# A change to a kernel

A Trainium2 kernel in raw Bass. Each change is traced through the code before it is run; then its result is given, and at the end why.

## The inputs

From the reference program:

~~~python
kernel_name = 'mk_seq_preln_d4_jaxref_r8_4e0b3b'
~~~

The reference program's inputs, by name, type and shape:

~~~text
L0_attn_x: float32 [16, 512, 128]
L0_attn_qkv_w: float32 [128, 384]
L0_attn_qkv_b: float32 [384]
L0_attn_out_w: float32 [128, 128]
L0_attn_out_b: float32 [128]
L0_attn_norm1_w: float32 [128]
L0_attn_norm2_w: float32 [128]
L0_attn_mlp_w1: float32 [128, 512]
L0_attn_mlp_b1: float32 [512]
L0_attn_mlp_w2: float32 [512, 128]
L0_attn_mlp_b2: float32 [128]
L0_ffn_W_r: float32 [128, 128]
L0_ffn_W_k: float32 [128, 128]
L0_ffn_W_v: float32 [128, 128]
L0_ffn_mu_r: float32 [128]
L0_ffn_mu_k: float32 [128]
L1_attn_Wq: float32 [128, 16, 64]
L1_attn_Wkv_down: float32 [128, 32]
L1_attn_Wk_up: float32 [32, 16, 64]
L1_attn_Wv_up: float32 [32, 16, 64]
L1_attn_Wout: float32 [16, 64, 128]
L1_ffn_router_w0: float32 [128, 32]
L1_ffn_wg0: float32 [32, 128, 64]
L1_ffn_wu0: float32 [32, 128, 64]
L1_ffn_wd0: float32 [32, 64, 128]
L1_ffn_router_w1: float32 [128, 32]
L1_ffn_wg1: float32 [32, 128, 64]
L1_ffn_wu1: float32 [32, 128, 64]
L1_ffn_wd1: float32 [32, 64, 128]
L2_attn_Wq: float32 [128, 128]
L2_attn_bq: float32 [128]
L2_attn_Wk: float32 [128, 128]
L2_attn_bk: float32 [128]
L2_attn_Wv: float32 [128, 128]
L2_attn_bv: float32 [128]
L2_attn_Wo: float32 [128, 128]
L2_attn_bo: float32 [128]
L2_ffn_router_w: float32 [8, 128]
L2_ffn_expert_weights: float32 [8, 128, 128]
L3_attn_norm_w: float32 [128]
L3_attn_in_proj_w: float32 [772, 128]
L3_attn_conv_w: float32 [512, 4]
L3_attn_conv_b: float32 [512]
L3_attn_dt_bias: float32 [4]
L3_attn_A_log: float32 [4]
L3_attn_D_param: float32 [4]
L3_attn_gate_w: float32 [256]
L3_attn_out_proj_w: float32 [128, 256]
L3_ffn_gamma1: float32 [128]
L3_ffn_Wq: float32 [128, 128]
L3_ffn_bq: float32 [128]
L3_ffn_Wdown: float32 [128, 64]
L3_ffn_bdown: float32 [64]
L3_ffn_Wup: float32 [64, 256]
L3_ffn_bup: float32 [256]
L3_ffn_Wo: float32 [128, 128]
L3_ffn_bo: float32 [128]
L3_ffn_gamma2: float32 [128]
L3_ffn_Wg: float32 [128, 8]
L3_ffn_bg: float32 [8]
L3_ffn_We: float32 [8, 128, 128]
~~~

## The kernel

This version passes the check below. Parts that the changes do not touch are left out, as marked.

~~~python
from contextlib import ExitStack
import numpy as np
import concourse.bass as bass
from concourse import mybir
ALU = mybir.AluOpType
ACT = mybir.ActivationFunctionType
AX = mybir.AxisListType.X
F32 = mybir.dt.float32
BF16 = mybir.dt.bfloat16
U32 = mybir.dt.uint32
I32 = mybir.dt.int32
SEQS, T, D = 16, 512, 128
TAPS = 4
PAD = TAPS - 1
P = 128
NT = T // P
PAIR = (0, 1)
H = 16
DH = D // H
HG = 4
LAT = 32
HD1 = 64
NE1, HID = 32, 64
# ... lines 24 to 27 left out
GROUPS, CHOICES = 2, 2
SLOTS_OF_SEQ = CHOICES * NT * GROUPS
BLOCK = 2 * P
BLOCKS = SEQS * T * CHOICES // BLOCK + NE1
REGION = BLOCK + SEQS * T
# ... lines 33 to 38 left out
def program(nc, dram, x_in, out, sorted_x, sorted_y, kept_x, routes, returns, starts):
    with ExitStack() as ctx:
        def sb(name, shape, dt=F32):
            return ctx.enter_context(nc.sbuf_tensor(name, shape, dt))
        def pair_sb(name, shape, dt=F32):
            return [sb(f"{name}{q}", shape, dt) for q in PAIR]
        resident = [name for name in dram if name not in SETUP_ONLY + EXPERTS_ONLY]
        W = {name: sb("w_" + name, list(dram[name].shape), dram[name].dtype)[:] for name in resident}
# ... lines 47 to 52 left out
        X = pair_sb("x", [P, NT, D])
        A = pair_sb("a", [P, NT, D])
        B = pair_sb("b", [P, NT, D])
        HR = pair_sb("hres", [P, NT, D])
        F = pair_sb("f", [P, PAD + T])
        VA = pair_sb("va", [P, NT * H * (DH + 1) + 24])
# ... lines 59 to 62 left out
        VE = pair_sb("ve", [P, NT])
        arena = pair_sb("arena", [P, 7168])
        ring = sb("ring", [P, 6, T])
# ... lines 66 to 76 stand in the diff
            v = arena[q][:, at:at + n]
            names = " ".join("abc"[:len(shape)])
            kw = {k: s for k, s in zip("abc", shape)}
            return v.rearrange(f"p ({names}) -> p {names}", **kw) if len(shape) > 1 else v
        twin = [ctx.enter_context(nc.psum_tensor(f"twin{i}", [P, 2, 512], F32)) for i in range(4)]
        bank = [twin[i // 2][:, i % 2] for i in range(8)]
        def pb(q, b):
            return bank[4 * q + b]
        def pb3(q, b, n=4):
            return bank[4 * q + b].rearrange("p (t d) -> p t d", t=n)
        at = 0
# ... lines 88 to 98 left out
        setup = {name: ctx.enter_context(nc.semaphore(name)) for name in ("weights_loaded", "absorbed", "exp_a", "zeros",
                                                                          "fronts_clear")}
        loaded_first = [name for name in dram if name not in EXPERTS_ONLY]
        with nc.Block() as block:
            @block.sync
            def _(sp):
                for name in loaded_first:
                    sp.dma_start(W[name], dram[name]).then_inc(setup["weights_loaded"], 16)
                sp.wait_ge(setup["weights_loaded"], 16 * len(loaded_first))
# ... lines 108 to 115 stand in the diff
            @block.tensor
            def _(pe):
                pe.wait_ge(setup["weights_loaded"], 16 * len(loaded_first))
# ... lines 119 to 127 left out
                last.then_inc(setup["absorbed"], 1)
            @block.vector
            def _(dve):
                dve.wait_ge(setup["absorbed"], 1)
# ... lines 132 to 134 left out
                for j in range(HG):
                    of_head = slice(LAT * j, LAT * (j + 1))
# ... lines 137 to 140 left out
                dve.wait_ge(setup["exp_a"], 1)
                dve.tensor_scalar(neg_a[:], neg_a[:], -1.0, None, ALU.mult)
            @block.scalar
# ... lines 144 to 163 stand in the diff
        at_lat = [cut(q, 2048, T) for q in PAIR]
        at_lv = [cut(q, 2560, NT, LAT) for q in PAIR]
# ... lines 166 to 172 left out
        at_q4 = [cut(q, 2048, HG, T) for q in PAIR]
        at_va = [cut(q, 4096, NT, H * (DH + 1) + 24) for q in PAIR]
# ... lines 175 to 181 stand in the diff
        mo_m8 = [cut(q, 512, 8, 8) for q in PAIR]
        mo_i8 = [cut(q, 576, 8, 8) for q in PAIR]
# ... lines 184 to 222 left out
        ident, ident_b = W["ident"], W["ident_b"]
# ... lines 224 to 234 left out
        def send_rows(pool, sg):
            for q in PAIR:
                for n in range(SLOTS_OF_SEQ):
                    r = n % (NT * GROUPS)
                    pool.indirect_dma_start(sorted_x[r % GROUPS],
                                            bass.IndirectOffsetOnAxis(ap=slot_of[:, q, n:n + 1], axis=0),
                                            normed[q][:, r // GROUPS], None).then_inc(sg["m_sent"], 16)
# ... lines 242 to 247 left out
        for first, last in PARTS:
            if first == L1_EXPERTS + 1:
                sg = Signals()
                with nc.Block(no_gpsimd_drain=True) as block:
                    @block.sync
                    def _(sp):
                        for g in range(GROUPS):
                            sp.dma_start(ex_wd[g], dram["mo_wd2"][:, g]).then_inc(sg["e_wd"], 16)
                        sp.dma_start(ex_routes, routes.rearrange("b q p c -> p (b q) c")).then_inc(sg["e_routes"], 16)
# ... lines 257 to 263 stand in the diff
                        sp.wait_ge(setup["fronts_clear"], 16 * GROUPS)
                        of_block = [sp.alloc_register(f"start_of_block{i}") for i in range(4)]
                        for u in range(UNITS + STORE_LAG):
                            v = u - STORE_LAG
                            if v >= 0:
                                sp.wait_ge(sg["e_y"], v + 1)
# ... lines 270 to 272 left out
                            if u < UNITS:
                                sp.load(of_block, start_row[0:1, 4 * u:4 * (u + 1)])
                                if u >= AHEAD:
                                    sp.wait_ge(sg["e_turn"], u - AHEAD + 1)
                                for g in range(GROUPS):
                                    at = sp.snap(of_block[g], min_val=0, max_val=NE1 * REGION - BLOCK)
                                    rows = sorted_x[g][bass.ds(at, BLOCK)]
# ... lines 280 to 370 left out
                        def done(ins):
                            chain[0] += 1
                            ins.then_inc(sg["dve_order"], 1)
                            dve.wait_ge(sg["dve_order"], chain[0])
# ... lines 375 to 441 left out
            with nc.Fori(0, SEQS // 2) as pair:
                sg = Signals()
                with nc.Block(no_gpsimd_drain=True) as block:
# ... lines 445 to 560 left out
                    def _(dve):
# ... lines 562 to 564 left out
                        def done(ins):
                            chain[0] += 1
                            ins.then_inc(sg["dve_order"], 1)
                            dve.wait_ge(sg["dve_order"], chain[0])
# ... lines 569 to 613 left out
                            def divide(c):
                                if not 0 <= c < QUARTETS:
                                    return
                                q, g = divmod(c, HG)
                                dve.wait_ge(sg[tag + "_inverse"], c + 1)
                                if tag == "l1":
                                    dve.wait_ge(sg["l1_values"], 3 * (c + 1))
                                    dve.tensor_tensor(at_y[q][g], bank[6], at_inv[tag], ALU.mult).then_inc(sg["l1_y"], 1)
                                else:
                                    dve.tensor_tensor(at_y[q][g], at_y[q][g], at_inv[tag], ALU.mult).then_inc(sg["l2_y"], 1)
# ... lines 624 to 638 left out
                        def l0_attention():
# ... lines 640 to 647 left out
                            for q in PAIR:
                                dve.memset(l0_st[q][:, :, :, H * (DH + 1):], 0.0)
                                for half in range(2):
                                    dve.wait_ge(sg["l0_kv_mm"], 2 * q + half + 1)
                                    kv = pb3(q, 2 + half, 2)
                                    bias = W["l0_bkv"].unsqueeze(1)
# ... lines 654 to 661 left out
                                for t in range(NT):
                                    for s in range(2):
                                        i = dve.tensor_scalar(l0_kcs[q][:, t, s], B[q][:, t], 0.0,
                                                              W["l0_cs_tok"][:, s, t:t + 1], ALU.max, ALU.mult)
                                i.then_inc(sg["l0_kcs"], 1)
# ... lines 667 to 708 stand in the diff
                                dve.wait_ge(sg["l0_out_mm"], q + 1)
                                done(dve.tensor_tensor(HR[q][:], HR[q][:], pb3(q, 1), ALU.add))
                                rms_stats(q, HR[q][:], B[q][:])
# ... lines 712 to 850 left out
                        def l2_attention():
                            for q in PAIR:
                                add_experts(q)
                                layernorm_stats(q)
# ... lines 855 to 863 stand in the diff
                                va = at_va[q][:, :, 0:H * (DH + 1)].rearrange("p t (h c) -> p t h c", h=H)
                                dve.tensor_tensor(va[:, :, :, 0:DH], pb3(q, 2).rearrange("p t (h c) -> p t h c", h=H),
                                                  W["l2_bv"].rearrange("p (h c) -> p h c", h=H).unsqueeze(1).broadcast_to(
                                                      [P, NT, H, DH]), ALU.add).then_inc(sg["l2_v"], 1)
# ... lines 868 to 1108 left out
                    def _(act):
                        top = [0]
                        def to_f(q, wait, n, ready, scale=1.0, b=0):
                            act.wait_ge(sg[wait], n)
                            act.activation(F[q][:, PAD:], pb(q, b), ACT.Copy, scale=scale).then_inc(sg[ready], 1)
                        def twin_attention(tag, beside):
                            act.preload_act_table_set("natural_log_exp_and_others")
                            def exponents(c, u):
# ... lines 1117 to 1119 left out
                                n = STEPS_OF * c + u
                                act.wait_ge(sg[tag + "_scores_t"], n + 1)
                                if n >= len(at_pt[tag]):
# ... lines 1123 to 1129 stand in the diff
                                q, g = divmod(c, HG)
                                act.wait_ge(sg["l2_values"], 3 * (c + 1))
                                act.activation(at_y[q][g], bank[6], ACT.Copy).then_inc(sg["l2_taken"], 1)
                            def invert(c):
                                if not 0 <= c < QUARTETS:
                                    return
                                act.wait_ge(sg[tag + "_sums"], c + 1)
                                if c >= 1:
                                    act.wait_ge(sg[tag + "_y"], c)
                                act.activation(at_inv[tag], bank[7], ACT.Ln).then_inc(sg[tag + "_log"], 1)
                                act.wait_ge(sg[tag + "_log"], c + 1)
                                act.activation(at_inv[tag], at_inv[tag], ACT.Exp, scale=-1.0).then_inc(sg[tag + "_inverse"], 1)
# ... lines 1142 to 1159 left out
                        def top2_exp(q, ex, w):
                            top[0] += 1
                            act.wait_ge(sg["top_shift"], top[0])
                            act.activation(ex, ex, ACT.Exp)
                            act.activation(w, w, ACT.Exp).then_inc(sg["top_exp"], 1)
# ... lines 1165 to 1189 stand in the diff
                                for m in range(4):
                                    act.wait_ge(sg["l0_up_mm"], 4 * q + m + 1)
                                    act.activation(l0_gelu[q][:, m], pb(q, 2 + m % 2), ACT.Gelu_apprx_tanh,
                                                   bias=W["l0_b1"][:, m:m + 1]).then_inc(sg["l0_gelu"], 1)
                        def l0_channel_mix():
                            for q in PAIR:
                                to_f(q, "c_turn", q + 1, "c_f")
                            for q in PAIR:
                                act.wait_ge(sg["c_k_mm"], q + 1)
                                act.activation(l0_gelu[q][:, 0], pb(q, 2), ACT.Relu).then_inc(sg["c_relu"], 1)
                            for q in PAIR:
                                act.wait_ge(sg["c_r_mm"], q + 1)
                                act.activation(B[q][:], pb3(q, 3), ACT.Tanh, scale=0.5).then_inc(sg["c_tanh"], 1)
                        def l1_attention():
                            def take_turned(q):
                                act.wait_ge(sg["l1_turn"], q + 1)
                                act.activation(F[q][:, PAD:], bank[6 + q], ACT.Copy).then_inc(sg["l1_f"], 1)
                            def take_queries(n):
                                act.wait_ge(sg["l1_q_mm"], n + 1)
                                act.activation(at_q[n // HG][:, n % HG], bank[QUERY_BANK[n]], ACT.Copy,
                                               scale=HD1 ** -0.5).then_inc(sg["l1_q"], 1)
# ... lines 1211 to 1288 left out
                        def l3_ffn():
                            for q in PAIR:
                                to_f(q, "f_turn", q + 1, "f_f", W["l3f_g1"][:, 0:1])
                            for q in PAIR:
                                act.wait_ge(sg["f_down_mm"], q + 1)
                                act.activation(ht_dt[q][0:64], pb(q, 0)[0:64], ACT.Identity,
                                               bias=W["l3f_bd"][0:64, 0:1]).then_inc(sg["f_dt"], 1)
# ... lines 1296 to 1298 left out
                            for q in PAIR:
# ... lines 1300 to 1302 left out
                                act.activation(mo_lg[q][:, 0:NT, 0:NE2], mo_lg[q][:, 0:NT, 0:NE2],
                                               ACT.Exp).then_inc(sg["f_gexp"], 1)
# ... lines 1305 to 1309 left out
                    def _(pe):
                        def turn(q, src, wait, n, ready, b=0):
                            pe.wait_ge(sg[wait], n)
                            for t in range(NT):
                                i = pe.transpose(pb(q, b)[:, t * P:(t + 1) * P], src[:, t], ident)
                            i.then_inc(sg[ready], 1)
                        def tokens_by(q, b, w, width):
# ... lines 1317 to 1329 stand in the diff
                                n = SLOT[kind, c, u]
                                if n >= 3:
# ... lines 1332 to 1334 left out
                                    else:
                                        pe.wait_ge(sg[tag + "_exp"], STEPS_OF * c0 + u0 + 1)
                                return twin[n % 3]
                            def rows_of(j):
                                return slice(LAT * j, LAT * (j + 1))
                            def scores(c, u):
                                if not 0 <= c < QUARTETS:
                                    return
                                if tag == "l2" and u == 0:
                                    pe.wait_ge(sg[f"l2_rows{c // HG}{c % HG}"], 16 * 2 * HG)
                                if tag == "l1" and u == 0:
                                    pe.wait_ge(sg["l1_q"], c + 1)
                                    pe.wait_ge(sg["l1_lat"], c // HG + 1)
                                if (tag, c, u) == ("l1", 0, 2):
                                    pe.wait_ge(sg["l1_lv"], 1)
                                if (tag, c, u) == ("l1", 0, 4):
                                    pe.wait_ge(sg["l1_q"], 4)
                                keys, queries = row_sets(c)
                                s = slot("scores", c, u)
                                at = 0
                                for i in TILES_OF[u // 2]:
                                    w = P * (i + 1)
                                    for e in range(2):
                                        r = rows_of(2 * (u % 2) + e)
                                        last = pe.matmul(s[:, e, at:at + w], queries[r, P * i:P * (i + 1)], keys[r, 0:w],
                                                         start=(at == 0), stop=True, skip_group_check=True)
                                    at += w
                                last.then_inc(sg[tag + "_scores"], 1)
# ... lines 1363 to 1411 left out
                            def values(c, b):
                                if not 0 <= c < QUARTETS:
                                    return
                                q, g = divmod(c, HG)
                                pe.wait_ge(sg[tag + "_masked"], STEPS_OF * c + 2 * b + 2)
                                if b == 0 and c >= 1:
                                    pe.wait_ge(sg["l1_y" if tag == "l1" else "l2_taken"], c)
                                if (tag, c, b) == ("l1", 0, 0):
                                    pe.wait_ge(sg["l1_q"], QUARTETS)
                                weigh(c, b, 6, lambda m, j: of_value(q, m, HG * g + j)).then_inc(sg[tag + "_values"], 1)
# ... lines 1422 to 1446 left out
                            for c in range(-2, QUARTETS + 1):
                                for u in range(STEPS_OF):
# ... lines 1449 to 1472 left out
                                    elif u == 4:
                                        values(c, 0)
                        def l0_attention():
                            for q in PAIR:
# ... lines 1477 to 1485 stand in the diff
                                        t = 2 * half + u
                                        i = pe.matmul(pb(q, 2 + half)[:, u * 2 * D:(u + 1) * 2 * D],
# ... lines 1488 to 1552 stand in the diff
                                    for j in range(HG):
                                        i = pe.matmul(pb3(q, 1)[:, t], l0_y[q][j][:, t * P:(t + 1) * P],
                                                      W["l0_wo4"][:, j], start=(j == 0), stop=(j == HG - 1),
                                                      skip_group_check=True)
# ... lines 1557 to 1566 left out
                            for q in PAIR:
                                pe.wait_ge(sg["l0_gelu"], 4 * (q + 1))
                                for t in range(NT):
                                    for m in range(4):
                                        i = pe.matmul(pb3(q, 1)[:, t], l0_gelu[q][:, m, t * P:(t + 1) * P],
                                                      W["l0_w2"][:, m], start=(m == 0), stop=(m == 3),
                                                      skip_group_check=True)
# ... lines 1574 to 1857 left out
                        for layer in (l0_attention, l0_channel_mix, l1_attention, l1_route, l2_attention, l2_moe,
                                      l3_mamba, l3_ffn)[first:last]:
# ... lines 1860 to 1865 stand in the diff
WIDTH = tuple(sum(T - P * m for m in keys) for keys in KEYS_OF)
QUERY_BANK = (5, 6, 7, 6, 6, 7, 6, 6)
# ... lines 1868 to 1876 left out
def tables():
    f4 = np.float32
# ... lines 1879 to 1889 left out
    c["mask_row"] = np.concatenate([np.zeros((P, T - P)), np.where(i[None, :] > i[:, None], NEG, 0)], 1).astype(bf)
    c["mask_tb"] = np.where(i[None, :] < i[:, None], NEG, 0).astype(bf)
# ... lines 1892 to 1906 stand in the diff
    n = np.arange(len(PAIR) * SLOTS_OF_SEQ)
    first = NE1 * REGION + P * (n // GROUPS)[None, :] + i[:, None]
# ... lines 1909 to 1914 left out
def kernel(**inputs):
# ... lines 1916 to 1922 left out
    def rows(v):
        return np.broadcast_to(v.reshape(1, -1), (P, v.size))
    def col(v):
        return v.reshape(-1, P).T
    a = dict(tables())
# ... lines 1928 to 1934 stand in the diff
    a["l0_w1"], a["l0_b1"] = g["L0_attn_mlp_w1"], col(g["L0_attn_mlp_b1"])
    a["l0_w2"] = g["L0_attn_mlp_w2"].reshape(4, P, D).transpose(1, 0, 2)
# ... lines 1937 to 1981 left out
    sorted_x = [nc.dram_tensor(f"sorted_x{i}", (NE1 * REGION + SPARE, D), F32).ap() for i in range(GROUPS)]
# ... lines 1983 to 1990 left out
~~~

## The check

Each version is built for the chip and then run in the instruction-level simulator with its race detector on. The run must end, and the outputs must be finite and agree with the reference within bounds. A version can fail by a data race, a semaphore race, a deadlock, NaN or inf, wrong values, a read of memory that it has not written, or a refusal by the build. The simulator fills memory that was never written with NaN and refuses most reads of bytes that still belong to an earlier tile. The race detector takes semaphore waits and drains, with what follows from them, as order. Queue order serves between TensorE's matmuls and transposes, except in the row-tile case below; on another engine it does not order a compute instruction's write after an earlier compute instruction's read, whatever the distance. It also counts as data races, when nothing orders them, two engines on one PSUM bank and 32-partition quadrant, reads included; two matmuls from different row tiles of one tiling mode into one bank and quadrant; and two Pool instructions in which different Q7 cores both read or both write the same 16 partitions, the cores being counted from each operand's start partition. A wait on an engine's compute instruction covers its earlier compute instructions. Most reads of SBUF or PSUM bytes last written under another tensor's name are refused, padding included.

## Change 1, to the kernel above

~~~diff
--- before.py
+++ after.py
@@ -66,11 +66,12 @@
         got = pair_sb("got", [P, SLOTS_OF_SEQ, D])
         routed = sb("routed", [P, len(PAIR), 3 * SLOTS_OF_SEQ])
         back = sb("back", [P, len(PAIR), 2 * SLOTS_OF_SEQ])
-        start_row = sb("start_row", [1, 2 * GROUPS * BLOCKS], I32)
+        zeros = sb("zeros", [P, 2 * D])
+        start_row = X[0][0:1].rearrange("p t d -> p (t d)")[:, 0:2 * GROUPS * BLOCKS].bitcast(I32)
         normed = [got[q][:, 0:NT] for q in PAIR]
         slot_of, filled = W["mo_first_slots"], W["mo_filled"]
-        PR = [ring[:, i] for i in range(3)]
-        PT = [ring[:, 3 + i].rearrange("p (t d) -> p t d", t=NT) for i in range(3)]
+        PR = [ring[:, i] for i in PAIR]
+        PT = [ring[:, 3 + i].rearrange("p (t d) -> p t d", t=NT) for i in PAIR]
         def cut(q, at, *shape):
             n = int(np.prod(shape))
             assert at + n <= 7168
@@ -108,8 +109,9 @@
             @block.gpsimd
             def _(pool):
                 pool.memset(minus_half[:], -0.5)
+                pool.memset(zeros[:], 0.0).then_inc(setup["zeros"], 1)
                 for q in PAIR:
-                    pool.memset(got[q][:], 0.0).then_inc(setup["zeros"], 1)
+                    pool.memset(normed[q], 0.0)
                 for q in PAIR:
                     pool.memset(VA[q][:], 1.0)
                     pool.memset(F[q][:], 0.0)
@@ -144,20 +146,26 @@
             def _(act):
                 act.wait_ge(setup["weights_loaded"], 16 * len(loaded_first))
                 act.activation(neg_a[:], W["l3_alog"], ACT.Exp).then_inc(setup["exp_a"], 1)
-                act.wait_ge(setup["zeros"], 2)
+                act.wait_ge(setup["zeros"], 1)
                 for rows in sorted_x:
                     fronts = rows[0:NE1 * REGION].rearrange("(e r) d -> e r d", r=REGION)[:, 0:BLOCK]
                     act.dma_start(fronts.rearrange("e (p i) d -> p e (i d)", i=2),
-                                  got[1][:, 8:10].rearrange("p i d -> p (i d)").unsqueeze(1).broadcast_to([P, NE1, 2 * D])
+                                  zeros[:].unsqueeze(1).broadcast_to([P, NE1, 2 * D])
                                   ).then_inc(setup["fronts_clear"], 16)
-        l0_q, l0_k = ([cut(q, T * i, T) for q in PAIR] for i in range(2))
-        l0_km = [[cut(c, 1664 + T * g, T) for g in range(HG)] for c in range(2)]
-        l0_kcs = [cut(q, 3712, NT, 2, P) for q in PAIR]
-        l0_qcs = [cut(q, 4736, 2, T) for q in PAIR]
-        l0_st = [cut(q, 5760, (NT - 1) * 2 * (H * (DH + 1) + 24)).rearrange("p (c s d) -> p c s d", c=NT - 1, s=2)
+        l0_k4 = [cut(q, 0, HG, T) for q in PAIR]
+        l0_q4 = [cut(q, 2048, HG, T) for q in PAIR]
+        l0_kcs = [cut(q, 4096, NT, 2, P) for q in PAIR]
+        l0_qcs = [cut(q, 5120, 2, T) for q in PAIR]
+        l0_st = [cut(q, 6144, (NT - 1) * 2 * (H * (DH + 1) + 24)).rearrange("p (c s d) -> p c s d", c=NT - 1, s=2)
                  for q in PAIR]
-        l0_tmp = [cut(q, 6768, 2, H * (DH + 1)) for q in PAIR]
-        l0_y = [[B[q][:].rearrange("p t d -> p (t d)"), PR[q][:], cut(q, 1024, T), cut(q, 3712, T)] for q in PAIR]
+        l0_spare = [got[q][:].rearrange("p n d -> p (n d)") for q in PAIR]
+        l0_q = [l0_spare[q][:, 1536:2048] for q in PAIR]
+        l0_pt = [ring[:, 2 * n:2 * n + 2] for n in range(3)] + [
+            l0_spare[q][:, 512:1536].rearrange("p (e t) -> p e t", e=2) for q in PAIR]
+        l0_inv = [HR[n][:].rearrange("p t d -> p (t d)") for n in range(2)]
+        l0_tmp = [HR[q][:].rearrange("p t d -> p (t d)")[:, 0:2 * H * (DH + 1)].rearrange("p (s c) -> p s c", s=2)
+                  for q in PAIR]
+        l0_y = [[B[q][:].rearrange("p t d -> p (t d)"), cut(q, 4096, T), cut(q, 4608, T), l0_q[q]] for q in PAIR]
         VAT = [VA[q][:, 0:NT * H * (DH + 1)].rearrange("p (t h c) -> p t h c", t=NT, h=H) for q in PAIR]
         l0_gelu = [cut(q, 0, 4, T) for q in PAIR]
         at_q = [cut(q, 0, HG, T) for q in PAIR]
@@ -175,7 +183,6 @@
         at_kq = [(B[q][:].rearrange("p t d -> p (t d)"), HR[q][:].rearrange("p t d -> p (t d)")) for q in PAIR]
         at_pt["l2"] = ([cut(q, 4768, 2, T) for q in PAIR] + [ring[:, 2 * n:2 * n + 2] for n in range(3)])
         at_shift = [cut(q, 5792, NT, HG, LAT) for q in PAIR]
-        at_rec = sb("inverse_sums", [P, NT * HG])[:]
         at_y = [[t[q][:].rearrange("p t d -> p (t d)") for t in (A, B, HR)] + [cut(q, 6656, T)] for q in PAIR]
         mo_lg = [cut(q, 0, 8, NE1) for q in PAIR]
         mo_ex = [cut(q, 256, 8, NE1) for q in PAIR]
@@ -257,7 +264,7 @@
                         sp.wait_ge(sg["e_starts"], 1)
                         sp.dma_start(starts, ex_start_i[0:BLOCKS]).then_inc(sg["e_starts_out"], 16)
                         sp.wait_ge(sg["e_starts_out"], 16)
-                        sp.dma_start(start_row[:], starts.rearrange("p v -> (p v)").unsqueeze(0)
+                        sp.dma_start(start_row, starts.rearrange("p v -> (p v)").unsqueeze(0)
                                      ).then_inc(sg["e_start_row"], 16)
                         sp.wait_ge(sg["e_start_row"], 16)
                         sp.wait_ge(sg["m_sent"], 16 * 2 * SLOTS_OF_SEQ)
@@ -667,42 +674,43 @@
                                 dve.wait_ge(sg["l0_q"], q + 1)
                                 dve.tensor_tensor(l0_qcs[q], l0_q[q].unsqueeze(1).broadcast_to([P, 2, T]),
                                                   W["l0_cs_feat"], ALU.mult).then_inc(sg["l0_qcs"], 1)
-                            for q in PAIR:
+                            def weigh_lags(n):
+                                dve.wait_ge(sg["l0_scores"], n + 1)
+                                if n >= len(l0_pt):
+                                    dve.wait_ge(sg["l0_av"], (n - len(l0_pt)) // 2 + 1)
+                                dve.tensor_tensor(l0_pt[n % len(l0_pt)].rearrange("p e (c t) -> p (e c) t", c=NT),
+                                                  twin[n % 2][:].rearrange("p e (c t) -> p (e c) t", c=NT),
+                                                  W["l0_mask"].unsqueeze(1).broadcast_to([P, 2 * NT, P]),
+                                                  ALU.mult).then_inc(sg["l0_probt"], 1)
+                            def take_states(q):
                                 for c in range(NT - 1):
                                     dve.wait_ge(sg["l0_state_mm"], (NT - 1) * q + c + 1)
-                                    s_ps = pb(q, c)[:, 0:2 * H * (DH + 1)].rearrange("p (s c) -> p s c", s=2)
+                                    s_ps = bank[STATE_BANK[q][c]][:, 0:2 * H * (DH + 1)].rearrange("p (s c) -> p s c", s=2)
                                     bd = W["l0_diag"].unsqueeze(1).broadcast_to([P, 2, H * (DH + 1)])
                                     st = l0_st[q][:, :, :, 0:H * (DH + 1)]
+                                    n = (NT - 1) * q + c
                                     if c == 0:
-                                        done(dve.tensor_tensor(st[:, c], s_ps, bd, ALU.mult))
+                                        dve.tensor_tensor(st[:, c], s_ps, bd, ALU.mult).then_inc(sg["l0_state_taken"], 1)
+                                        dve.wait_ge(sg["l0_state_taken"], n + 1)
                                     else:
-                                        done(dve.tensor_tensor(l0_tmp[q], s_ps, bd, ALU.mult))
+                                        dve.tensor_tensor(l0_tmp[q], s_ps, bd, ALU.mult).then_inc(sg["l0_state_taken"], 1)
+                                        dve.wait_ge(sg["l0_state_taken"], n + 1)
                                         done(dve.tensor_tensor(st[:, c], st[:, c - 1], l0_tmp[q], ALU.add))
                                 dve.engine_nop().then_inc(sg["l0_state"], 1)
-                            def invert(c):
-                                dve.wait_ge(sg["l0_norm_mm"], c + 1)
-                                if c >= 1:
-                                    dve.wait_ge(sg["l0_rec_mm"], c)
-                                done(dve.tensor_scalar(at_rec, bank[4][:, 0:NT * HG], 1e-6, None, ALU.add))
-                                dve.reciprocal(at_rec, at_rec).then_inc(sg["l0_rec"], 1)
                             def divide(c):
                                 q, j = divmod(c, HG)
-                                dve.wait_ge(sg["l0_rec_mm"], c + 1)
-                                dve.tensor_tensor(l0_y[q][j], l0_y[q][j], bank[7], ALU.mult
+                                dve.wait_ge(sg["l0_inverse"], c + 1)
+                                dve.tensor_tensor(l0_y[q][j], l0_y[q][j], l0_inv[c % 2], ALU.mult
                                                   ).then_inc(sg["l0_ctx"], 1)
-                            for n in range(NT * QUARTETS):
-                                dve.wait_ge(sg["l0_scores"], n + 1)
-                                if n >= 3:
-                                    dve.wait_ge(sg["l0_av"], n - 2)
-                                dve.tensor_tensor(PT[n % 3][:], bank[n % 3].rearrange("p (g t) -> p g t", g=HG),
-                                                  W["l0_mask"].unsqueeze(1).broadcast_to([P, HG, P]),
-                                                  ALU.mult).then_inc(sg["l0_probt"], 1)
-                                if n >= NT + 2 and n % NT == 2:
-                                    invert(n // NT - 1)
-                                if n >= NT + 2 and n % NT == 3:
-                                    divide(n // NT - 1)
-                            invert(QUARTETS - 1)
-                            divide(QUARTETS - 1)
+                            for c in range(QUARTETS + 2):
+                                if c < QUARTETS:
+                                    weigh_lags(2 * c)
+                                    weigh_lags(2 * c + 1)
+                                if c == 0:
+                                    take_states(0)
+                                    take_states(1)
+                                if c >= 2:
+                                    divide(c - 2)
                             for q in PAIR:
                                 done(dve.tensor_tensor(HR[q][:], A[q][:],
                                                        W["l0_bo"].unsqueeze(1).broadcast_to([P, NT, D]), ALU.add))
@@ -855,9 +863,9 @@
                             for q in PAIR:
                                 layernorm_apply(q, "l2_a")
                             for q in PAIR:
-                                for s, (bias, table) in enumerate((("l2_bk", "l2_rope_k"), ("l2_bq", "l2_rope_q"))):
+                                for s, bias in enumerate(("l2_bk", "l2_bq")):
                                     dve.wait_ge(sg["l2_qk_mm"], 2 * q + s + 1)
-                                    dve.scalar_tensor_tensor(at_kq[q][s], pb(q, s), W[bias], W[table], ALU.add,
+                                    dve.scalar_tensor_tensor(at_kq[q][s], pb(q, s), W[bias], W["l2_rope_k"], ALU.add,
                                                              ALU.mult).then_inc(sg["l2_roped"], 1)
                                 dve.wait_ge(sg["l2_v_mm"], q + 1)
                                 dve.wait_ge(sg["l2_ones"], q + 1)
@@ -1123,7 +1131,7 @@
                                     act.wait_ge(sg[tag + "_values"], (n - len(at_pt[tag])) // 2 + 1)
                                 act.activation(at_pt[tag][n % len(at_pt[tag])][:, :, 0:w],
                                                twin[SLOT["scores_t", c, u] % 3][:, :, 0:w],
-                                               ACT.Exp).then_inc(sg[tag + "_exp"], 1)
+                                               ACT.Exp, scale=1.0 if tag == "l1" else DH ** -0.5).then_inc(sg[tag + "_exp"], 1)
                             def take_values(c):
                                 if not 0 <= c < QUARTETS:
                                     return
@@ -1165,25 +1173,37 @@
                         def l0_attention():
                             for q in PAIR:
                                 to_f(q, "l0_turn", q + 1, "l0_f", W["l0_n1"][:, 0:1])
-                            for q in PAIR:
-                                act.wait_ge(sg["l0_k_mm"], q + 1)
-                                act.activation(l0_k[q], pb(q, 0), ACT.Relu, bias=W["l0_bk"][:, 0:1]
-                                               ).then_inc(sg["l0_k"], 1)
+                            act.preload_act_table_set("natural_log_exp_and_others")
+                            for q in PAIR:
                                 act.wait_ge(sg["l0_q_mm"], q + 1)
-                                act.activation(l0_q[q], pb(q, 1), ACT.Relu, bias=W["l0_bq"][:, 0:1]
+                                act.activation(l0_q[q], pb(q, 0), ACT.Relu, bias=W["l0_bq"][:, 0:1]
                                                ).then_inc(sg["l0_q"], 1)
+                            def take_rows(n):
+                                q, j, s = n // 8, n % 8 // 2, n % 2
+                                act.wait_ge(sg["l0_rows_mm"], n + 1)
+                                act.activation((l0_k4, l0_q4)[s][q][:, j], bank[ROWS_BANK[q][n % 2]], ACT.Relu,
+                                               bias=W["l0_b4"][:, HG * s + j:HG * s + j + 1]).then_inc(sg["l0_rows"], 1)
+                            def invert(c):
+                                act.wait_ge(sg["l0_norm_mm"], c + 1)
+                                if c >= 2:
+                                    act.wait_ge(sg["l0_ctx"], c - 1)
+                                act.activation(l0_inv[c % 2], bank[6 + c % 2], ACT.Ln, bias=W["l0_eps"][:, 0:1]
+                                               ).then_inc(sg["l0_log"], 1)
+                                act.wait_ge(sg["l0_log"], c + 1)
+                                act.activation(l0_inv[c % 2], l0_inv[c % 2], ACT.Exp, scale=-1.0
+                                               ).then_inc(sg["l0_inverse"], 1)
+                            for n in range(8):
+                                take_rows(n)
                             for c in range(QUARTETS + 2):
+                                if c < 2:
+                                    for n in range(8 + 4 * c, 12 + 4 * c):
+                                        take_rows(n)
+                                if 1 <= c < QUARTETS + 1:
+                                    act.wait_ge(sg["l0_av"], c)
+                                    act.activation(l0_y[(c - 1) // HG][(c - 1) % HG], bank[4 + (c - 1) % 2], ACT.Copy
+                                                   ).then_inc(sg["l0_y"], 1)
                                 if c >= 2:
-                                    act.wait_ge(sg["l0_av"], NT * (c - 1))
-                                    act.activation(l0_y[(c - 2) // HG][(c - 2) % HG], bank[5 + c % 2], ACT.Copy
-                                                   ).then_inc(sg["l0_y"], 1)
-                                if c < QUARTETS:
-                                    q, j = divmod(c, HG)
-                                    act.wait_ge(sg["l0_k"], q + 1)
-                                    for g in range(HG):
-                                        h = HG * g + j
-                                        act.activation(l0_km[c % 2][g], l0_k[q], ACT.Copy,
-                                                       scale=W["of_head"][:, h:h + 1]).then_inc(sg["l0_km"], 1)
+                                    invert(c - 2)
                             for q in PAIR:
                                 to_f(q, "l0_turn3", q + 1, "l0_f3", W["l0_n2"][:, 0:1])
                             for q in PAIR:
@@ -1317,13 +1337,6 @@
                             for t in range(NT):
                                 i = pe.matmul(pb(q, b)[:, t * width:(t + 1) * width],
                                               F[q][:, PAD + t * P:PAD + (t + 1) * P], w, start=True, stop=True)
-                            return i
-                        def spread_inverses():
-                            for t in range(NT):
-                                for g in range(HG):
-                                    n = HG * t + g
-                                    i = pe.matmul(bank[7][32 * g:32 * (g + 1), P * t:P * (t + 1)],
-                                                  at_rec[:, n:n + 1].broadcast_to([P, 32]), ident, start=True, stop=True)
                             return i
                         def twin_attention(tag, row_sets, of_value, beside):
                             def slot(kind, c, u):
@@ -1477,9 +1490,7 @@
                                 turn(q, B[q], "l0_b", q + 1, "l0_turn")
                             for q in PAIR:
                                 pe.wait_ge(sg["l0_f"], q + 1)
-                                pe.matmul(pb(q, 0), W["l0_wqkv"][:, D:2 * D], F[q][:, PAD:], start=True,
-                                          stop=True).then_inc(sg["l0_k_mm"], 1)
-                                pe.matmul(pb(q, 1), W["l0_wqkv"][:, 0:D], F[q][:, PAD:], start=True,
+                                pe.matmul(pb(q, 0), W["l0_wqkv"][:, 0:D], F[q][:, PAD:], start=True,
                                           stop=True).then_inc(sg["l0_q_mm"], 1)
                                 for half in range(2):
                                     for u in range(2):
@@ -1488,65 +1499,93 @@
                                                       F[q][:, PAD + t * P:PAD + (t + 1) * P], W["l0_wqkv"][:, D:3 * D],
                                                       start=True, stop=True)
                                     i.then_inc(sg["l0_kv_mm"], 1)
-                            for q in PAIR:
+                            def rows_of(g):
+                                return slice(LAT * g, LAT * (g + 1))
+                            def project_rows(n):
+                                q, j, s = n // 8, n % 8 // 2, n % 2
+                                if n < 8:
+                                    pe.wait_ge(sg["l0_f"], 2)
+                                if n % 8 >= 2:
+                                    pe.wait_ge(sg["l0_rows"], n - 1)
+                                pe.matmul(bank[ROWS_BANK[q][n % 2]], W[("l0_wk4", "l0_wq4")[s]][:, j], F[q][:, PAD:],
+                                          start=True, stop=True).then_inc(sg["l0_rows_mm"], 1)
+                            def scores(n):
+                                c4, half = divmod(n, 2)
+                                q, j = divmod(c4, HG)
+                                if half == 0:
+                                    pe.wait_ge(sg["l0_rows"], 16 if q else 8)
+                                if n == 1:
+                                    pe.wait_ge(sg["l0_kcs"], 1)
+                                if n >= 2:
+                                    pe.wait_ge(sg["l0_probt"], n - 1)
+                                for c in range(NT):
+                                    tok = slice(P * c, P * (c + 1))
+                                    for e in range(2):
+                                        r = rows_of(2 * half + e)
+                                        i = pe.matmul(twin[n % 2][:, e, tok], l0_k4[q][r, j, tok], l0_q4[q][r, j, tok],
+                                                      start=(c == 0), stop=True, skip_group_check=True)
+                                i.then_inc(sg["l0_scores"], 1)
+                            def states(q):
                                 pe.wait_ge(sg["l0_kcs"], q + 1)
-                                pe.wait_ge(sg["l0_q"], q + 1)
+                                pe.wait_ge(sg["l0_q"], 2)
                                 for c in range(NT - 1):
+                                    if q == 1 and c >= 1:
+                                        pe.wait_ge(sg["l0_state_taken"], c)
+                                    into = bank[STATE_BANK[q][c]]
                                     for s in range(2):
-                                        i = pe.matmul(pb(q, c)[:, s * H * (DH + 1):(s + 1) * H * (DH + 1)],
+                                        i = pe.matmul(into[:, s * H * (DH + 1):(s + 1) * H * (DH + 1)],
                                                       l0_kcs[q][:, c, s], VA[q][:, H * (DH + 1) * c:H * (DH + 1) * (c + 1)],
                                                       start=True, stop=True)
                                     i.then_inc(sg["l0_state_mm"], 1)
-                            pe.wait_ge(sg["l0_state"], 2)
-                            pe.wait_ge(sg["l0_qcs"], 2)
-                            units = NT * QUARTETS
-                            for n in range(units + 4):
-                                if n < units:
-                                    (q, j), c = divmod(n // NT, HG), n % NT
-                                    tok = slice(c * P, (c + 1) * P)
-                                    if n >= 3:
-                                        pe.wait_ge(sg["l0_probt"], n - 2)
-                                    for g in range(HG):
-                                        if c == 0:
-                                            pe.wait_ge(sg["l0_km"], n + g + 1)
-                                        i = pe.matmul(bank[n % 3][:, g * P:(g + 1) * P], l0_km[n // NT % 2][g][:, tok],
-                                                      l0_q[q][:, tok], start=True, stop=True)
-                                    i.then_inc(sg["l0_scores"], 1)
-                                if 2 <= n < units + 2:
-                                    m = n - 2
-                                    c4, c = divmod(m, NT)
-                                    q, j = divmod(c4, HG)
-                                    tok = slice(c * P, (c + 1) * P)
-                                    pe.wait_ge(sg["l0_probt"], m + 1)
-                                    if c == 0 and c4 >= 2:
-                                        pe.wait_ge(sg["l0_y"], c4 - 1)
-                                    out_of = [bank[5 + c4 % 2][32 * g:32 * (g + 1), tok] for g in range(HG)]
+                            def values(c4):
+                                q, j = divmod(c4, HG)
+                                pe.wait_ge(sg["l0_probt"], 2 * c4 + 2)
+                                pe.wait_ge(sg["l0_state"], 2)
+                                pe.wait_ge(sg["l0_qcs"], q + 1)
+                                if c4 >= 2:
+                                    pe.wait_ge(sg["l0_y"], c4 - 1)
+                                into = bank[4 + c4 % 2]
+                                for c in range(NT):
+                                    tok = slice(P * c, P * (c + 1))
                                     for s in range(2 if c else 0):
                                         for g in range(HG):
                                             at = (DH + 1) * (HG * g + j)
-                                            pe.matmul(out_of[g], l0_st[q][:, c - 1, s, at:at + 32], l0_qcs[q][:, s, tok],
-                                                      start=False, stop=False, skip_group_check=True)
+                                            pe.matmul(into[rows_of(g), tok], l0_st[q][:, c - 1, s, at:at + 32],
+                                                      l0_qcs[q][:, s, tok], start=False, stop=False, skip_group_check=True)
                                     for g in range(HG):
                                         at = (DH + 1) * (H * c + HG * g + j)
-                                        i = pe.matmul(out_of[g], VA[q][:, at:at + 32], PT[m % 3][:, g], start=(c == 0),
+                                        i = pe.matmul(into[rows_of(g), tok], VA[q][:, at:at + 32],
+                                                      l0_pt[(2 * c4 + g // 2) % len(l0_pt)][:, g % 2, tok], start=(c == 0),
                                                       stop=True, skip_group_check=True)
-                                    i.then_inc(sg["l0_av"], 1)
-                                if n >= NT + 2 and n % NT == 2:
-                                    c4 = n // NT - 1
-                                    pe.wait_ge(sg["l0_y"], c4 + 1)
-                                    if c4 >= 1:
-                                        pe.wait_ge(sg["l0_rec"], c4)
-                                    for t in range(NT):
-                                        i = pe.matmul(bank[4][:, HG * t:HG * (t + 1)],
-                                                      l0_y[c4 // HG][c4 % HG][:, t * P:(t + 1) * P], W["sel_norm"],
-                                                      start=True, stop=True)
-                                    i.then_inc(sg["l0_norm_mm"], 1)
-                                if n >= NT + 2 and n % NT == 3:
-                                    c4 = n // NT - 1
-                                    pe.wait_ge(sg["l0_rec"], c4 + 1)
-                                    if c4 >= 1:
-                                        pe.wait_ge(sg["l0_ctx"], c4)
-                                    spread_inverses().then_inc(sg["l0_rec_mm"], 1)
+                                i.then_inc(sg["l0_av"], 1)
+                            def spread_norms(c4):
+                                q, j = divmod(c4, HG)
+                                pe.wait_ge(sg["l0_y"], c4 + 1)
+                                if c4 >= 2:
+                                    pe.wait_ge(sg["l0_log"], c4 - 1)
+                                else:
+                                    pe.wait_ge(sg["l0_rows"], 16)
+                                pe.matmul(bank[6 + c4 % 2], W["sel_sum"], l0_y[q][j], start=True, stop=True
+                                          ).then_inc(sg["l0_norm_mm"], 1)
+                            for n in range(8):
+                                project_rows(n)
+                            for c4 in range(QUARTETS + 2):
+                                if c4 < QUARTETS:
+                                    scores(2 * c4)
+                                if c4 < 2:
+                                    if c4 == 0:
+                                        scores(1)
+                                        states(0)
+                                        states(1)
+                                        pe.wait_ge(sg["l0_state_taken"], 4)
+                                    for n in range(8 + 4 * c4, 12 + 4 * c4):
+                                        project_rows(n)
+                                if 0 < c4 < QUARTETS:
+                                    scores(2 * c4 + 1)
+                                if 1 <= c4 < QUARTETS + 1:
+                                    values(c4 - 1)
+                                if c4 >= 2:
+                                    spread_norms(c4 - 2)
                             for q in PAIR:
                                 pe.wait_ge(sg["l0_ctx"], HG * (q + 1))
                                 for t in range(NT):
@@ -1860,6 +1899,8 @@
                             layer()
                 clear_signals()
 QUARTETS = len(PAIR) * HG
+STATE_BANK = ((4, 5, 6), (7, 4, 5))
+ROWS_BANK = ((1, 5), (6, 7))
 STEPS_OF = 6
 TILES_OF = ((3,), (2,), (1, 0))
 KEYS_OF = ((0,), (1,), (2, 3))
@@ -1892,15 +1933,13 @@
     c["tri"] = (i[:, None] <= i[None, :]).astype(f4)
     c["neg_tri"] = -c["tri"]
     c["ones"] = np.ones((P, P), f4)
-    c["sel_norm"] = (i[:, None] == 32 * np.arange(HG)[None, :] + DH).astype(f4)
     c["sel_sum"] = ((i[:, None] // LAT == i[None, :] // LAT) & (i[:, None] % LAT == DH)).astype(f4)
     c["iota"] = np.broadcast_to(np.arange(NE1), (P, NE1)).astype(f4)
     theta = (np.arange(T, dtype=f4)[:, None] * np.power(f4(10000.0), f4(-2.0) * np.arange(DH // 2, dtype=f4) / f4(DH)))
     rope = (np.cos(theta.astype(np.float64)) + np.sin(theta.astype(np.float64)))
     rows = np.stack([rope[:, p % (DH // 2)] for p in range(P)])
-    c["of_head"] = (i[:, None] // DH == np.arange(H)[None, :]).astype(f4)
+    c["l0_eps"] = np.full((P, 1), 1e-6, f4)
     c["l2_rope_k"] = rows.astype(f4)
-    c["l2_rope_q"] = (rows / np.sqrt(DH)).astype(f4)
     c["before_b"] = (i[:, None] < i[None, :]).astype(bf)
     c["mo_block"] = np.stack([i, BLOCK * i], 1).astype(f4)
     c["mo_filled"] = np.broadcast_to(np.tile(BLOCK + REGION * np.arange(NE1), GROUPS), (P, GROUPS * NE1)).astype(f4)
@@ -1928,7 +1967,13 @@
     w = g["L0_attn_qkv_w"]
     b = g["L0_attn_qkv_b"]
     a["l0_wqkv"] = w
-    a["l0_bq"], a["l0_bk"] = col(b[0:D]), col(b[D:2 * D])
+    a["l0_bq"] = col(b[0:D])
+    def by_rows(v):
+        o = np.zeros((v.shape[0], HG, HG, LAT), v.dtype)
+        o[..., 0:DH] = v.reshape(-1, HG, HG, DH).transpose(0, 2, 1, 3)
+        return o.reshape(-1, HG, P)
+    a["l0_wq4"], a["l0_wk4"] = by_rows(w[:, 0:D]), by_rows(w[:, D:2 * D])
+    a["l0_b4"] = np.concatenate([by_rows(b[None, D:2 * D])[0], by_rows(b[None, 0:D])[0]]).T
     a["l0_bkv"] = rows(b[D:])
     a["l0_wo4"], a["l0_bo"] = by_quartet(g["L0_attn_out_w"]), rows(g["L0_attn_out_b"])
     a["l0_n1"], a["l0_n2"] = col(g["L0_attn_norm1_w"]), col(g["L0_attn_norm2_w"])
~~~

### Trace

1. Hunks in order.
 - Buffers: `zeros` added; `start_row` becomes a view of X[0]; PR and PT shrink to two entries each.
 - Setup: Pool clears `zeros` and `normed` instead of all of `got`; the fronts DMA reads `zeros`.
 - l0 layout: l0_k4/l0_q4, kcs, qcs and st move in the arena; l0_q and two l0_pt buffers sit in `got`; l0_inv and l0_tmp lie over HR; l0_y moves.
 - `at_rec` goes, and start_row's DMA target follows the view.
 - DVE l0: weigh_lags, take_states, divide. l2: one rope table, scale moved into Exp.
 - ACT l0: take_rows and invert by Ln/Exp. PE l0: project_rows, scores, states, values, spread_norms over banks 0-7; STATE_BANK and ROWS_BANK.
 - Tables: l0_eps, l0_wq4, l0_wk4 and l0_b4 come; sel_norm, of_head, l2_rope_q and l0_bk go.

2. start_row: BLOCKS = 16*512*2/256 + 32 = 96, so the view has 2*2*96 = 384 of X[0]'s 512 columns on partition 0. It is written by DMA and read after `sp.wait_ge(sg["e_start_row"], 16)`, under X[0]'s own name. Whether the experts block uses X[0] otherwise stands in lines left out.

3. zeros: `pool.memset(zeros[:], 0.0).then_inc(setup["zeros"], 1)` is met by `act.wait_ge(setup["zeros"], 1)`. The source [P, 32, 256] matches the fronts view. Closed. `got` has 16*128 = 2048 columns: normed takes 0-511, l0_pt 512-1535, l0_q 1536-2047. No overlap.

4. Arena: k4 0-2047, q4 2048-4095, kcs 4096-5119, qcs 5120-6143, st 6144 + 3*2*(144+24) = 7152, under 7168. l0_y[q][1], [2] cover kcs, which PE reads in states; ACT writes them after `l0_av`, later on PE. l0_y[q][3] covers l0_q, read by DVE for qcs; values waits `l0_qcs` first.

5. SBUF growth: zeros 1024 + wq4/wk4 4096 + about 36 bytes, less rope_q 2048, start_row 1536 and about 150 others: about 1.4 KiB. The total cannot be formed.

6. Can PE, ACT and DVE deadlock? project_rows(0..7) alternates banks 1 and 5, with `l0_rows >= n-1` from n = 2. scores(0) waits rows 8, scores(1) kcs 1, then states(0), states(1), whose c = 1 waits taken 1 and c = 2 taken 2. DVE gives probt 1, 2, then the states. ACT at c = 0 takes rows 8-11 and PE projects them after taken 4. At c4 = 1 PE runs scores(2), rows 12-15, scores(3), values(0) with probt 2 and state 2. Middle trip c4 = 4: scores(8) waits rows 16 and probt 7. DVE's weigh_lags(5) waits av 1, which values(0) gave at c4 = 1. Last: spread_norms(7) waits y 8 and log 6; ACT's invert(7) waits ctx 6; divide(7) waits inverse 8. Every producer comes earlier, so no cycle.

7. l0_pt has five slots. Slot n%5 was last read by values((n-5)//2), and the wait is av (n-5)//2+1. Right for n = 5 (av 1) and n = 15 (av 6).

8. PSUM. Scores use banks 0-3: bank 1's rows are taken by rows 8; bank 0's query read by ACT comes before those rows on ACT; banks 2 and 3 were kv of q = 0, and kcs 1 follows those reads. Values use banks 4 and 5 after state 2. Norms use banks 6 and 7 after rows 16, then log. One place stays: STATE_BANK[0][2] is bank 6, which is pb(1, 2), kv of q = 1. states(0) waits only `l0_kcs >= 1` and `l0_q >= 2`. The second is ACT's count and says nothing of DVE's kv reads for q = 1. If kcs of q = 0 is made before q = 1's kv is read, PE's write to bank 6 is unordered with that read. The loop between kv and kcs runs through lines 654 to 661, left out, so this stays possible rather than settled.

9. Values accumulate: c = 0 uses start=True per 32-partition row group, later c adds with clear bits in new columns; the PSUM rules of the Trainium skill allow that: a start clears the whole bank on the quadrant, later columns overwrite first and then add. The four starts write different quadrants. Scores: start only at c = 0 for each e, but two row groups (e = 0, 1) go to separate banks of the twin; halves go to separate twins. No row-tile conflict within a bank, since the next use of a twin waits for probt.

10. HR as l0_tmp, then l0_inv. tmp's last reader is a done() add before `l0_state`; ACT's Ln into HR comes after values, which wait state 2. Ordered. ACT rewriting l0_inv[c%2] waits `l0_ctx >= c-1`, which covers divide(c-2). Ordered.

11. What follows the last divides? The loop ends with c = 8: divide(6), reading l0_inv[0] = HR[0]; c = 9: divide(7), reading HR[1]. The next printed lines are `for q in PAIR: done(dve.tensor_tensor(HR[q][:], A[q][:], ...))`. For q = 0 DVE writes all of HR[0], with no wait after divide(7) issues. Does some earlier wait cover divide(6)? divide(7)'s wait is inverse 8. ACT's invert(7) waited ctx 7-1 = 6, so it covers divide(5) only; its norm_mm 8 comes from PE after y 8 and log 6, neither of which needs ctx 7. divide incs `l0_ctx`, but DVE never waits it here. So the read of HR[0] by divide(6) and the write of HR[0] are two DVE instructions ordered by queue alone, which does not order a write after an earlier read.

12. Could the previous layout have had this? There the divide read bank[7] and no instruction of the divide stage read HR, so the HR write had no such neighbour. The hazard arrives with l0_inv. The HR[1] write is covered: done() of the HR[0] write waits for it, hence for divide(7).

13. Remaining: the l2 change uses rope_k for both and scale DH**-0.5 in Exp, equal to the dropped table's 1/sqrt(DH). by_rows gives columns LAT*g+d for head HG*g+j, agreeing with `at = (DH+1)*(HG*g+j)`. l0_b4 holds k then q, agreeing with HG*s+j.

14. Ranking: the HR[0] write after divide(6)'s read lacks a wait on every schedule, in the first pair of sequences; the bank 6 question would be the same class. Values and termination look sound. The forecast is a data race.

Verdict before the run: it fails with a data race (chance of passing: 8 in 100).

### Result

The version failed with a data race.

~~~text
PsumBankConflict: PSUM bank conflict (core 0): PE WRITE(twin3) and the earlier DVE READ(twin3) both use PSUM bank 6, partitions 0-31, and nothing orders them: the earlier instruction is DVE instruction #65 and engine PE is only synchronized with DVE instructions through #60.
Prior Instruction I-661 : DVE TensorTensor out=[dt.float32@va1_set+144:[[600, 128], [9, 16], [1, 8]]] in=[dt.float32@twin3_set+384:[[1024, 128], [1, 128]], dt.float32@w_l0_bkv_set+128:[[256, 128], [1, 128]]] op=AluOpType.add  update:S[signal14]++1
Current Instruction I-1661 :  PE Matmult out=[dt.float32@twin3_set:[[1024, 128], [1, 144]]] in=[dt.float32@va0_set+288:[[600, 128], [1, 144]], dt.float32@arena0_set+4608:[[7168, 128], [1, 128]]] start_tensor_calc=True stop_tensor_calc=True tile_size=(128, 128) tile_position=(0, 0) 
~~~

## Trying a fix

Step 8 found it: the matmul is `states(0)` at c = 2 (arena0 + 4608, va0 + 288) writing bank 6; I-661, DVE #65, reads sequence 1's kv there. PE knows DVE through #60. `l0_kcs >= 2` covers that read. Step 11's HR[0] slip is mended too.

~~~diff
--- before.py
+++ after.py
@@ -712,4 +712,5 @@
                                 if c >= 2:
                                     divide(c - 2)
+                            dve.wait_ge(sg["l0_ctx"], QUARTETS)
                             for q in PAIR:
                                 done(dve.tensor_tensor(HR[q][:], A[q][:],
@@ -1527,5 +1528,5 @@
                                 i.then_inc(sg["l0_scores"], 1)
                             def states(q):
-                                pe.wait_ge(sg["l0_kcs"], q + 1)
+                                pe.wait_ge(sg["l0_kcs"], 2)
                                 pe.wait_ge(sg["l0_q"], 2)
                                 for c in range(NT - 1):
~~~

The second `l0_kcs` follows both sequences' kv reads on DVE, so the states no longer meet them in bank 6. It needs PE's earlier kv products and ACT's first `l0_q`, neither of which waits for the states, so no cycle arises. `l0_ctx >= 8` follows all eight divides and orders their HR reads before the HR writes. No space or new signal is added. A fault in left-out lines, hidden by this early stop, remains the main risk. Chance of passing: 80 in 100.

The patched version passed the check.

The run confirms that the reported bank 6 pair is now ordered; the patched version was not run on a chip. The patch cures that fault, with more order than needed: `states(0)` needs the second `l0_kcs` only at c = 2, so its first two states, in banks 4 and 5, now also wait for kv reads of q = 1 in banks that they do not write. That this count follows the kv reads rested on left-out lines. No run tested the `l0_ctx` hunk alone.

## Why change 1 failed

The deciding rule comes from the check and from the Trainium skill's PSUM page: the accesses of two engines to one bank and quadrant must be ordered, reads included and even for different columns. Before the change, the states wrote bank 6 as `pb(q, c)` only for q = 1, after `l0_kcs >= 2`. On a chip, an overlap raises `PSUM_COLLISION` and colliding reads mostly return wrong data (not run).

The trace in hindsight. The verdict named the right class but rested on another cause, the HR[0] write after divide(6) in step 11. Step 8 named the reported pair and left it "possible rather than settled", because the loop between kv and kcs is partly left out; the message settles it.

Step 14's ranking did not match the run: it puts HR[0] ahead and leaves bank 6 a "question", but the run reported bank 6, and the states run before any divide.

The HR doubt recounts correctly: invert(7) waits ctx 6, so divide(6), the seventh, is uncovered. The failing run stopped earlier and did not report that race, and the patched version waits for all eight divides, so no run shows it.

To carry over. When a change moves matmul outputs to other PSUM banks, list the last accesses of other engines to each bank, whichever sequence of the pair they serve, and check that the waits before the new write cover all of them, directly or through a later instruction.
